# A change to a kernel

A Trainium2 kernel in raw Bass. Each change is traced through the code before it is run; then its result is given, and at the end why.

## The inputs

The reference program's inputs, by name, type and shape:

~~~text
L0_attn_hidden_states: float32 [4, 1024, 256]
L0_attn_Wqa: float32 [256, 192]
L0_attn_Wqb: float32 [192, 2048]
L0_attn_Wkva: float32 [256, 128]
L0_attn_Wkvb: float32 [64, 3072]
L0_attn_Wo: float32 [2048, 256]
L0_ffn_gate_w: float32 [16, 256]
L0_ffn_w_gate_up: float32 [16, 256, 352]
L0_ffn_w_down: float32 [16, 176, 256]
L0_ffn_shared_gate_up: float32 [256, 704]
L0_ffn_shared_down: float32 [352, 256]
~~~

## The kernel

This version passes the check below. Parts that the changes do not touch are left out, as marked.

~~~python
from collections import namedtuple
from contextlib import ExitStack
import numpy as np
import concourse.bass as bass
from concourse import mybir
ALU = mybir.AluOpType
ACT = mybir.ActivationFunctionType
AX_X = mybir.AxisListType.X
F32, F16, BF16 = mybir.dt.float32, mybir.dt.float16, mybir.dt.bfloat16
I32, U32 = mybir.dt.int32, mybir.dt.uint32
ds = bass.ds
P = 128
B, S, D = 4, 1024, 256
H, QL, NOPE, ROPE, VD = 16, 192, 64, 64, 128
C = 64
HD = NOPE + ROPE
TB = S // P
NT = B * TB
KD = D // P
NQ = H * HD
E, I_E, TOPK = 16, 176, 2
SI = 2 * I_E
KE = 88
EPS = 1e-5
LIST = NT * P + P
DUMMY = E * LIST
NMT = (NT * P * TOPK) // P + E
ROW = 2 * D + 2
NY = TOPK * NT * P
# ... lines 30 to 85 left out
        self.eng, self.sem, self.per, self.first, self.n = eng, sem, per, first, 0
# ... lines 87 to 93 left out
def build(nc, x, wqaT, wqb_peT, wqb_nopeT, wkva, wkT, wvT, wo, gateT, wgu, wd, wsg, wsd,
# ... lines 95 to 97 left out
    with ctx:
        def sb(name, shape, dt):
            return ctx.enter_context(nc.sbuf_tensor(name, shape, dt))
        def sem(name):
            return ctx.enter_context(nc.semaphore(name))
        lists = nc.dram_tensor("lists", [DUMMY + P, ROW], F16, kind="Internal").ap()
        y_exp = nc.dram_tensor("y_exp", [NY, D], F32, kind="Internal").ap()
# ... lines 105 to 122 left out
        dense_sb = weights[:, 0:2 * NT * D].bitcast(F32).rearrange("p (t n) -> p t n", t=NT)
# ... lines 124 to 143 left out
        NPE = (H + 1) * ROPE
# ... lines 145 to 147 left out
        qs = work[:, 2 * NPE:2 * NPE + H * HD].bitcast(F16).rearrange("p (s h d) -> p s h d", s=2, h=H)
# ... lines 149 to 153 left out
        pT = sb("pT", [P, 2, 2, 2, 512], F16)
# ... lines 155 to 179 left out
        dest_f = sb("dest_f", [P, TOPK], F32)
# ... lines 181 to 185 left out
        ot = of_ps[:, 0, :].bitcast(F16)
# ... lines 187 to 193 stand in the diff
                   used_ready pads tab_ready tab_made tab_turned gu_amax gu_red gu_scale split
                   m_xT m_xTs m_gu m_gate m_q m_hid m_hi m_lo m_hT m_hTs m_down m_y
                   passed c_w w_exp c_sum c_y0 c_out dense_in""".split()
        s = namedtuple("Signals", names)(*(sem(n) for n in names))
# ... lines 198 to 203 stand in the diff
        stored = [sem(f"stored{k}") for k in range(2)]
        xg_in = [sem(f"xg_in{k}") for k in range(XG)]
        first_free = [sem(f"first_free{k}") for k in range(4)]
        m_out = [sem(f"m_out{k}") for k in range(8)]
        c_loaded = [sem(f"c_loaded{k}") for k in range(8)]
# ... lines 209 to 228 left out
        SPLITS = [
# ... lines 230 to 237 left out
        FIRST = 5
        wgu_v = wgu.rearrange("e (k p) j -> p k e j", k=KD)
        wd_v = wd.rearrange("e (k p) n -> p k e n", p=KE)
        gu_raw = ga.rearrange("p (k e j) -> p k e j", k=KD, e=E)
        d_raw = gb.rearrange("p (k e j) -> p k e j", k=2, e=E)
        gu_w, d_w = work[:, NPE:NPE + 2 * I_E], work[:, NPE + 2 * I_E:NPE + 2 * I_E + D]
        SPLIT_STEPS = 3 * KD
        E4 = 4
# ... lines 246 to 272 left out
        CT = 2
        CB = 8
        NC = NT // CT
        c_in = [carve(q_mem if q < CB // 2 else work, (q % (CB // 2)) * TOPK * CT * D, (TOPK, CT, D), F32)[0] for q in range(CB)]
        cmp_k, _ = carve(x_sb[:, :, :].rearrange("p a n -> p (a n)"), 0, (E, NT), F32)
        w_e, os_at = carve(os_mem, 0, (NT, E), F32)
        w_d, os_at = carve(os_mem, os_at, (NT, E), F32)
# ... lines 280 to 296 left out
        w_s, w_t = xn[:, 0:NT], xn[:, NT:2 * NT]
# ... lines 298 to 303 stand in the diff
        def bank_of(name, n):
            return early_banks[first_use(name, n)[1]] if n < 2 else f_ps
        def released(name, n):
            if n < 2:
                use, k = first_use(name, n)
                return first_free[k], use + 1
            return s.side_free, JOB[name, n] + 1
        def own_wait(eng):
            eng.sem_inc(s.passed, 1)
        block = ctx.enter_context(nc.Block())
        @block.sync
        def _(sp):
            def load(dst, src, done):
                sp.dma_start(dst, src).then_inc(done, 16)
            for e in range(2):
                half = slice(e * NOPE, (e + 1) * NOPE)
# ... lines 320 to 332 left out
            def load_x(m):
                sp.wait_ge(s.ln1_done, 2 * (m - XS + 1))
                sp.dma_start(x_sb[:, m % XS, :], x[m * P:(m + 1) * P, :]).then_inc(xin[m % XS], 16)
# ... lines 336 to 339 left out
            def turn_x(m):
                sp.wait_ge(s.ln1_done, 2 * (m + 1))
                if has(m - 3):
                    sp.wait_ge(s.side_made, JOB["q1", m - 3] + 1)
                sp.dma_start_transpose(xT[:, m % 3].rearrange("p a k n -> p (a k) n"), xs[:, :]).then_inc(s.xT_in, 16)
            def turn_x2(p):
                sp.wait_ge(s.ln2_done, 2 * (p + 1))
                if has(p - 1):
                    sp.wait_ge(s.side_made, JOB["up", p - 1] + 1)
                sp.dma_start_transpose(x2T[:, :, :, :].rearrange("p a k n -> p (a k) n"),
                                       xs2[:, p % 2, 0, 0:2 * D]).then_inc(s.x2T_in, 16)
            def turn_queries(n):
                sp.wait_ge(s.rope_done, n + 1)
                for name in ("q0", "q1"):
                    sp.wait_ge(*released(name, n))
# ... lines 355 to 361 stand in the diff
                if i < 2 and has(n - 2):
# ... lines 363 to 365 left out
            def turn_output(p, hh):
                sp.wait_ge(s.lo_o, 2 * p + hh + 1)
                if p == 0 and hh == 0:
                    sp.wait_ge(s.lo_made, FIRST + 1)
                if has(p - 1):
                    sp.wait_ge(s.side_made, JOB["out", p - 1] + 1)
# ... lines 372 to 378 left out
            def section(t):
# ... lines 380 to 409 left out
                if has(n) and i not in (0, 2, 3):
                    if n < 2 or n % TB > 0:
                        turn_keys(n)
                    turn_queries(n)
                if has(q) and i is not None and i < 4:
                    store_dense(q)
            turn_x(0)
            load_x(2)
# ... lines 418 to 428 stand in the diff
                row = sp.value_load(tab[0:1, 0, ds(n, 1)], min_val=0, max_val=DUMMY)
                sp.dma_start(xg(q, 0, ROW), lists[ds(row, P), :]).then_inc(xg_in[q], 16)
            def early_rows(first, last):
                for n in range(first, last):
# ... lines 433 to 435 left out
            def write_pad(e):
                row = sp.value_load(free_i[0:1, ds(e, 1)], min_val=0, max_val=DUMMY - P)
# ... lines 438 to 473 left out
            with sp.Fori(EARLY // XG + PAD_ROUNDS, NMT // XG) as m:
                for q in range(XG):
# ... lines 476 to 490 stand in the diff
            n = GROUP[i] // 2
# ... lines 492 to 496 left out
        def norm(eng, n, p):
            k0, k1 = (0 if has(n) else 1), (2 if has(p) else 1)
            w = [ln_w[:, a, k0:k1] for a in range(3)]
            var, y, u = w
            st_ = Steps(eng, s.ln_s, LN_STEPS, lambda per, k: per * n + k)
            eng.wait_ge(s.stats, n + 1)
            st_.do(eng.tensor_scalar(var, ln_mv[:, k0:k1, 1], EPS, None, ALU.add))
            st_.do(eng.tensor_scalar(y.bitcast(I32), var.bitcast(I32), -0.5, SEED, ALU.mult, ALU.add))
            for _ in range(NEWTON):
                st_.do(eng.tensor_tensor(u, y, var, ALU.mult))
                st_.do(eng.tensor_tensor(u, u, y, ALU.mult))
                st_.do(eng.tensor_scalar(u, u, -0.5, 1.5, ALU.mult, ALU.add))
                st_.do(eng.tensor_tensor(y, y, u, ALU.mult))
            parts = []
            if has(p):
                if has(p - 2):
                    eng.wait_ge(scattered[p % 2], 16 * TOPK * (p // 2))
                row = xs2[:, p % 2, 0]
                parts.append((1, x1[:, p % 2, :], row[:, 0:D], row[:, D:2 * D], p, s.ln2_done))
            if has(n):
                if n > 0:
                    eng.wait_ge(s.xT_in, 16 * n)
                parts.append((0, x_sb[:, n % XS, :], xs[:, 0:D], xs[:, D:2 * D], n, s.ln1_done))
            for k, src, hi, lo, tile, done in parts:
                eng.tensor_scalar(xn[:, :], src, ln_mv[:, k, 0:1], ln_w[:, 1, k:k + 1], ALU.subtract, ALU.mult).then_inc(xn_s[k], 1)
                eng.wait_ge(xn_s[k], tile + 1)
                eng.tensor_copy(hi, xn[:, :]).then_inc(done, 1)
                eng.wait_ge(done, 2 * tile + 1)
                eng.tensor_tensor(lo, xn[:, :], hi, ALU.subtract).then_inc(done, 1)
                eng.wait_ge(done, 2 * tile + 2)
            eng.sem_inc(s.normed, 1)
# ... lines 528 to 530 left out
        def _(pe_):
# ... lines 532 to 552 left out
            def fold_out(first, last):
                pe_.wait_ge(s.w_o, 16 * 2)
                for pair in range(first, last):
                    if pair >= 2:
                        pe_.wait_ge(s.wo_copied, pair - 1)
                    for h in range(4 * pair, 4 * pair + 4):
                        made = mm(t_ps[h % 2 * C:(h % 2 + 1) * C, pair % 2, h % 4 // 2 * D:][:, 0:D], r_wvT[:, h, :], r_wo[:, h, :],
                                  True, True)
                    made.then_inc(s.wo_made, 1)
            def split_product(o, lhs, rhs, done):
                n = len(done)
                first = True
                for k in done:
                    for a, b in ((0, 0), (0, 1), (1, 0)):
                        last = mm(o, lhs(a, k), rhs(b, k), first, k == done[-1] and a == 1)
                        first = False
# ... lines 569 to 604 left out
            def down(q):
# ... lines 606 to 610 left out
                def rows(k):
                    return min(P, SI - k * P)
# ... lines 613 to 634 left out
            def scores(t, u, h):
# ... lines 636 to 642 stand in the diff
                    c0, c1 = j0 * P, j1 * P
# ... lines 644 to 658 left out
            def turn(t, u, h):
                i, g_ = t % TB, unit_of(t, u)
                L = (i + 1) * P
# ... lines 662 to 668 left out
            def values(t, u):
                i, g_ = t % TB, unit_of(t, u)
                G, U = GROUP[i], units(t)
# ... lines 672 to 714 left out
            for n in range(2):
                if n == 0:
                    pe_.wait_ge(s.lo_made, 1)
                latent(n)
                for k, name in enumerate(FIRST_JOBS[1:]):
                    if n == 0:
                        pe_.wait_ge(s.lo_made, k + 2)
# ... lines 722 to 730 stand in the diff
            values(NT - 1, units(NT - 1) - 1)
            pe_.wait_ge(s.tab_ready, 1)
            gates(NT - 2)
            def xg_transposes(n, q, par, m):
                pe_.wait_ge(xg_in[q], m * 16 + 16)
                for a in range(2):
                    for k in range(KD):
# ... lines 738 to 824 left out
        def _(act):
            def copy(o, i):
                return act.copy(o, i)
            def load(dst, src, done):
                act.dma_start(dst, src).then_inc(done, 16)
# ... lines 830 to 845 left out
            def hi_parts(splits):
                for raw, hi, lo, rows, col in splits:
                    act.activation(hi[0:rows], raw[0:rows], ACT.Copy, scale=winv[0:rows, col:col + 1]).then_inc(s.hi_made, 1)
            def out_weights(first, last):
                for pair in range(first, last):
                    act.wait_ge(s.wo_made, pair + 1)
                    copy(r_out[:, 2 * pair:2 * pair + 2, :].rearrange("p a n -> p (a n)"), t_ps[:, pair % 2, :]).then_inc(s.wo_copied, 1)
            act.wait_ge(s.scales, 1)
            hi_parts(SPLITS[:FIRST])
            def latent_copies(n):
# ... lines 856 to 858 left out
                if n >= KS:
                    act.wait_ge(k_in[n % KS], 16 * (n // KS))
                    act.wait_ge(s.ckv_ready, n - KS + 1)
                bank = bank_of("lat", n)
                copy(pe_of(n)[:, H, :], bank[:, C:2 * C])
                copy(ks_sb[:, n % KS, 0, 0:C], bank[:, 0:C]).then_inc(s.hi_q, 1)
            def rope_copy(n, g):
                act.wait_ge(s.side_made, JOB[f"pe{g}", n] + 1)
                if n > 1 and g == 0:
                    act.wait_ge(s.rope_done, n)
                copy(pe_of(n)[:, 8 * g:8 * g + 8, :],
# ... lines 870 to 882 stand in the diff
            def hidden_hi(q):
                act.wait_ge(s.side_free, JOB["up", q] + 1)
                if q > 0:
                    act.wait_ge(s.hT_in, 16 * q)
                copy(hs[:, 0, 0:SI], hid[:, :]).then_inc(s.hi_h, 1)
# ... lines 888 to 914 left out
            def exps(t, u, h):
                i, par, g_ = t % TB, u % 2, unit_of(t, u)
                G, L = GROUP[i], (i + 1) * P
                if h == 0:
                    act.wait_ge(s.max_ready, g_ + 1)
                if shifted(i, u):
                    half = probs[:, par, h * (G // 2) * L:(h + 1) * (G // 2) * L]
# ... lines 922 to 934 left out
            def exps_ahead(t, k, h):
                if k + 1 < units(t):
                    exps(t, k + 1, h)
                elif has(t + 1):
# ... lines 939 to 949 stand in the diff
                    prob_hi(t, k, 0)
                    side(t, k, 1)
                    exps_ahead(t, k, 0)
                    prob_hi(t, k, 1)
# ... lines 954 to 988 stand in the diff
                act.wait_ge(s.m_xT, n + 1)
                copy(xgT[:, par, :, :, :].rearrange("p a k n -> p (a k n)"), tt[par][:, 0:4 * P]).then_inc(s.m_xTs, 1)
            def expert_gate(n, par):
# ... lines 992 to 994 left out
                copy(m_hs[:, par, 0, :], m_h[:, par, :]).then_inc(s.m_hi, 1)
# ... lines 996 to 1016 left out
            for n in range(EARLY):
# ... lines 1018 to 1022 left out
                if n == 22:
                    for par in range(2):
                        act.wait_ge(stored[par], 16 * NT // 2)
                    act.wait_ge(s.side_made, JOB["down", NT - 1] + 1)
                    load(dense_sb, dense.rearrange("(t p) n -> p t n", p=P), s.dense_in)
                if n == 24:
                    act.wait_ge(s.c_w, 1)
                    act.activation(w_e[:, :, :].rearrange("p t e -> p (t e)"), w_d[:, :, :].rearrange("p t e -> p (t e)"),
                                   ACT.Exp).then_inc(s.w_exp, 1)
                    act.activation(w_t[:, :], w_t[:, :], ACT.Exp).then_inc(s.w_exp, 1)
            with act.Fori(EARLY // XB, NMT // XB - 1) as m:
                for q in range(XB):
# ... lines 1035 to 1046 stand in the diff
            def link(ins):
                link.n += 1
# ... lines 1049 to 1054 left out
            dve.wait_ge(s.c_in, 16 * 9)
# ... lines 1056 to 1061 left out
            dve.tensor_scalar(iota_k_sb[:, :], iota_k_sb[:, :], float(P - 1), None, ALU.add)
            dve.tensor_scalar(first_e[:, :], iota_e_sb[:, :], float(LIST), None, ALU.mult)
            dve.memset(ones_e[:, :], 1.0)
            dve.memset(amax_e[:, :], 0.0)
            link(dve.memset(amax[:, :], 0.0))
# ... lines 1067 to 1073 stand in the diff
                link(dve.tensor_scalar(amax_all[:, cols], amax_all[:, cols], 1e-30, None, ALU.max))
                link(dve.tensor_scalar(wamp[:, cols], amax_all[:, cols], 1.0 / WMAX, None, ALU.mult))
                link(dve.reciprocal(winv[:, cols], wamp[:, cols]))
            def lo_parts(first, last):
                for k in range(first, last):
                    raw, hi, lo, rows, col = SPLITS[k]
                    dve.wait_ge(s.hi_made, k + 1)
                    dve.scalar_tensor_tensor(lo[0:rows], raw[0:rows], winv[0:rows, col:col + 1], hi[0:rows],
                                             ALU.mult, ALU.subtract).then_inc(s.lo_made, 1)
# ... lines 1083 to 1101 left out
            def out_magnitudes():
                for n in range(H // 4):
                    dve.wait_ge(s.wo_copied, n + 1)
                    last = largest(amax_o[:, n:n + 1], r_out[:, 2 * n:2 * n + 2, :].rearrange("p a n -> p (a n)"))
                link(last)
                link(largest(amax[:, A_O:A_O + 1], amax_o[:, 0:H // 4]))
                dve.sem_inc(s.amax_ready, 1)
            def other_scales():
                dve.wait_ge(s.amax_reduced, 2)
                scales(slice(2, 6))
                dve.tensor_scalar(f_out, wamp[:, A_KV:A_KV + 1], wamp[:, A_O:A_O + 1], None, ALU.mult)
                dve.tensor_scalar(f_sgh, wamp[:, A_SG:A_SG + 1], 0.5, None, ALU.mult)
                link(dve.tensor_scalar(f_sd, wamp[:, A_SG:A_SG + 1], wamp[:, A_SG:A_SG + 1], 0.5 / HSCALE, ALU.mult, ALU.mult))
                link(dve.tensor_scalar(f_sd, f_sd, wamp[:, A_SD:A_SD + 1], None, ALU.mult))
# ... lines 1116 to 1126 stand in the diff
                if last == len(PIECES):
                    link(ins)
                    largest(amax[:, A_GU:A_GU + 1], amax_e[:, 0:half])
                    link(largest(amax[:, A_D:A_D + 1], amax_e[:, half:]))
                    dve.sem_inc(s.gu_amax, 1)
            def expert_scales():
# ... lines 1133 to 1137 left out
                dve.sem_inc(s.gu_scale, 1)
            def latent_lo(n):
                dve.wait_ge(s.hi_q, 3 * n + 1)
                dve.tensor_tensor(ks_sb[:, n % KS, 1, 0:C], bank_of("lat", n)[:, 0:C], ks_sb[:, n % KS, 0, 0:C],
                                  ALU.subtract).then_inc(released("lat", n)[0], 1)
            def latent_copy(n):
                dve.wait_ge(*released("lat", n))
                dve.scalar_tensor_tensor(ckv[:, :, n % TB, :], ks_sb[:, n % KS, :, 0:C], 1.0, ks_sb[:, n % KS, :, 0:C], ALU.mult,
                                         ALU.max).then_inc(s.ckv_ready, 1)
# ... lines 1147 to 1154 stand in the diff
                dve.tensor_tensor(pe_n, pe_n, rope_cos(n), ALU.mult).then_inc(s.rot_s, 1)
                dve.wait_ge(s.rot_s, 3 * n + 1)
                dve.tensor_tensor(pe_n, pe_n, rot2, ALU.add).then_inc(s.rot_s, 1)
# ... lines 1158 to 1164 stand in the diff
                half = 2 * p + hh
                if shifted(p % TB, hh):
                    dve.wait_ge(s.sum_done, p // TB + 1)
                dve.reciprocal(rsum[:, :], ssum[:, p % 2, hh * (H // 2):(hh + 1) * (H // 2)]).then_inc(s.o_evs, 1)
                dve.wait_ge(s.o_evs, half + 1)
                if half > 0:
                    dve.wait_ge(s.lo_o, half)
# ... lines 1172 to 1181 left out
            def means(n, p):
                if n > 0:
                    dve.wait_ge(s.normed, n)
                if has(n):
                    dve.wait_ge(xin[n % XS], 16 * (n // XS + 1))
                    last = dve.bn_stats(ln_st[:, 0, 0:6], x_sb[:, n % XS, :])
                if has(p):
                    dve.wait_ge(s.side_free, JOB["out", p] + 1)
                    last = dve.bn_stats(ln_st[:, 1, 0:6], x1[:, p % 2, :])
                last.then_inc(s.stat_s, 1)
                dve.wait_ge(s.stat_s, n + 1)
                if has(n):
                    last = dve.bn_aggr(ln_mv[:, 0, :], ln_st[:, 0, 0:6])
                if has(p):
                    last = dve.bn_aggr(ln_mv[:, 1, :], ln_st[:, 1, 0:6])
                last.then_inc(s.stats, 1)
# ... lines 1198 to 1267 left out
            def maxima(t, u):
                i, par, g_ = t % TB, u % 2, unit_of(t, u)
                G, L = GROUP[i], (i + 1) * P
# ... lines 1271 to 1281 left out
            def half_maxima(t, u):
                i, par, g_ = t % TB, u % 2, unit_of(t, u)
                G = GROUP[i]
# ... lines 1285 to 1296 left out
                if G == 1:
                    last = dve.scalar_tensor_tensor(nmax[:, par, 0:1], smax[:, par, 0:1], smax[:, par, 1:2], f_natt, ALU.max,
# ... lines 1299 to 1312 left out
            def prob_lo(t, u, h):
                w = P * len(half_tiles(t % TB, h))
                dve.wait_ge(s.hi_p, 2 * unit_of(t, u) + h + 1)
                dve.tensor_tensor(pT[:, u % 2, 1, h, 0:w], t_ps[:, h, 0:w], pT[:, u % 2, 0, h, 0:w],
                                  ALU.subtract).then_inc(s.lo_p, 1)
            def shifted_sums(t, u):
                i = t % TB
                G, L = GROUP[i], (i + 1) * P
                dve.tensor_reduce(ssum[:, t % 2, 0:G], probs[:, u % 2, 0:G * L].rearrange("p (g n) -> p g n", g=G),
                                  AX_X, ALU.add).then_inc(s.sum_done, 1)
            means(0, -1)
            means(1, -1)
            means(2, -1)
# ... lines 1326 to 1335 stand in the diff
            rope_sum(1)
            query_lo(1, 0)
            query_lo(1, 1)
# ... lines 1339 to 1351 stand in the diff
            def full_blocks():
                link(dve.scalar_tensor_tensor(cnt[:, :], iota_e_sb[:, :], -float(LIST), used[:, :], ALU.mult, ALU.add))
                link(dve.tensor_tensor(cmp_k[:, :, :], cnt[:, :].unsqueeze(2).broadcast_to([P, E, NT]),
                                       iota_k_sb[:, :].unsqueeze(1).broadcast_to([P, E, NT]), ALU.is_gt))
                link(dve.tensor_reduce(tiles_e[:, :], cmp_k[:, :, :], AX_X, ALU.add))
# ... lines 1357 to 1396 left out
            def section(t):
                for k in range(units(t)):
# ... lines 1399 to 1403 left out
                    if shifted(t % TB, k):
                        shifted_sums(t, k)
# ... lines 1406 to 1416 stand in the diff
                    if (t, k) == (NT - 1, 11):
# ... lines 1418 to 1420 left out
                    if (t, k) == (NT - 1, 14):
# ... lines 1422 to 1428 stand in the diff
            def expert_hidden(n, par):
                dve.wait_ge(s.m_gate, n + 1)
                dve.scalar_tensor_tensor(m_m[:, :], m_g[:, :], 1.0, s_ps[:, par, 0:I_E], ALU.add, ALU.mult).then_inc(s.m_q, 1)
# ... lines 1432 to 1435 left out
                dve.tensor_tensor(m_hs[:, par, 1, :], m_h[:, par, :], m_hs[:, par, 0, :], ALU.subtract).then_inc(s.m_lo, 1)
# ... lines 1437 to 1484 left out
            link(dve.tensor_reduce(w_s[:, :], w_e[:, :, :], AX_X, ALU.add))
# ... lines 1486 to 1503 stand in the diff
                def step(n, ins):
                    ins.then_inc(s.split, 1)
                    pool.wait_ge(s.split, SPLIT_STEPS * e + n)
# ... lines 1507 to 1514 stand in the diff
                    gu, d = (w[:, k, one].rearrange("p e s j -> p s (e j)") for w in (wgu_sb, wd_sb))
                    pool.tensor_tensor(gu_w, raw, winv[:, A_GU:A_GU + 1].broadcast_to([P, 2 * I_E]), ALU.mult)
                    step(3 * k + 1, pool.tensor_tensor(d_w[0:KE], raw_d, winv[0:KE, A_D:A_D + 1].broadcast_to([KE, D]), ALU.mult))
                    pool.tensor_copy(gu[:, 0, :], gu_w)
# ... lines 1519 to 1524 stand in the diff
                    for name in ("lat", "pe0", "pe1"):
                        pool.wait_ge(*released(name, n))
                else:
                    pool.wait_ge(s.side_free, max(JOB["pe1", n], JOB["lat", n]) + 1)
                if n == 1:
                    pool.wait_ge(s.rot_s, 2)
                for k in range(2):
                    sin_b = sin_sb[:, n % TB, k:ROPE:2].unsqueeze(1).broadcast_to([P, H + 1, ROPE // 2])
                    st_.do(pool.tensor_tensor(rot2[:, :, k:ROPE:2], pe_of(n)[:, :, 1 - k:ROPE:2], sin_b, ALU.mult))
                if shares_rope(n):
                    pool.sem_inc(s.rope_s, 4)
                    return
# ... lines 1537 to 1543 stand in the diff
                pool.tensor_tensor(qs[:, 1, :, NOPE:HD], pe[:, 0:H, :], qs[:, 0, :, NOPE:HD], ALU.subtract).then_inc(s.rope_done, 1)
            def out_lo(p, hh):
                pool.wait_ge(s.hi_o, 2 * p + hh + 1)
                pool.tensor_tensor(os_[:, 1, :], o_sb[:, :], os_[:, 0, :], ALU.subtract).then_inc(s.lo_o, 1)
            def hidden_lo(q):
                pool.wait_ge(s.hi_h, q + 1)
                pool.tensor_tensor(hs[:, 1, 0:SI], hid[:, :], hs[:, 0, 0:SI], ALU.subtract).then_inc(s.lo_h, 1)
            def picks(q):
                st_ = Steps(pool, s.pick_s, 3, lambda per, k: per * q + k)
                pool.wait_ge(s.ix_ready, q + 1)
                st_.do(pool.tensor_copy(ixf[:, :], top_ix[:, 0:TOPK]))
                for k in range(TOPK):
                    st_.do(pool.tensor_scalar(pick[:, k, :], iota_e_sb[:, :], ixf[:, k:k + 1], None, ALU.is_equal))
                pool.tensor_tensor(picked[:, :], pick[:, 0, :], pick[:, 1, :], ALU.add).then_inc(s.mask_ready, 1)
            def expert_rows(p):
                row = xs2[:, p % 2]
# ... lines 1560 to 1566 stand in the diff
                pool.wait_ge(s.side_free, JOB["down", q] + 1)
                if has(q - 2):
                    pool.wait_ge(scattered[par], 16 * TOPK * (q // 2))
                pool.tensor_copy(slot[:, par, :], slot_f[:, :]).then_inc(s.slot_done, 1)
                pool.wait_ge(s.slot_done, q + 1)
                for k in range(TOPK):
# ... lines 1573 to 1579 left out
            def section(t):
# ... lines 1581 to 1603 left out
                if i is not None and i >= 4:
# ... lines 1605 to 1620 stand in the diff
                k = q % XB
                pool.wait_ge(s.m_y, n + 2)
                own_wait(pool)
                pool.indirect_dma_start(y_exp, bass.IndirectOffsetOnAxis(xg(q, 2 * D, ROW).bitcast(I32), 0), m_ys[:, k, :],
# ... lines 1625 to 1645 left out
def kernel(**inputs):
# ... lines 1647 to 1658 left out
    arrays = {
# ... lines 1660 to 1671 left out
        "wsd": np.ascontiguousarray(g["L0_ffn_shared_down"]),
        "cos_t": tr(cos.reshape(TB, P, ROPE), 1, 0, 2),
        "sin_t": tr(sin.reshape(TB, P, ROPE), 1, 0, 2),
        "ident": np.eye(P, dtype=np.float32),
        "causal": np.where(k_at > q_at, np.float32(-3e38), np.float32(0)).astype(np.float32),
        "tri": (q_at < k_at).astype(np.float32),
# ... lines 1678 to 1684 stand in the diff
    out = nc.dram_tensor("layer_out", (NT * P, D), F32, kind="ExternalOutput").ap()
# ... lines 1686 to 1688 left out
~~~

## The check

Each version is built for the chip and then run in the instruction-level simulator with its race detector on. The run must end, and the outputs must be finite and agree with the reference within bounds. A version can fail by a data race, a semaphore race, a deadlock, NaN or inf, wrong values, a read of memory that it has not written, or a refusal by the build. The simulator fills memory that was never written with NaN and refuses most reads of bytes that still belong to an earlier tile.

## Change 1, to the kernel above

~~~diff
--- before.py
+++ after.py
@@ -187,7 +187,7 @@
         s_flat = s_ps[:, :, :].rearrange("p a n -> p (a n)")
         names = """c_in w_k zeros w_a w_o w_b c_ready qb_made qb_copied wq_made wq_copied wo_made wo_copied prep
                    amax_ready amax_reduced scales hi_made lo_made w_d
-                   stat_s stats ln_s normed row_s ln1_done xT_in side_made side_free hi_q rope_s rot_s rope_done qT_in ckv_ready
+                   stat_s stats ln_s normed row_s ln1_done xT_in side_made side_free hi_q rope_s rot_s rope_done ckv_ready
                    s_made maxs max_ready exp_done p_made hi_p lo_p pv_made sum_done
                    o_evs o_ready hi_o lo_o oT_in ln2_done x2T_in gate_done hi_h lo_h hT_in
                    lg_done top_s ix_ready pick_s mask_ready slot_s slot_done dense_done
@@ -198,6 +198,7 @@
         w_gu = [sem(f"gate_up_in{k}") for k in range(KD)]
         xin = [sem(f"x_in{k}") for k in range(XS)]
         k_in = [sem(f"keys_in{k}") for k in range(KS)]
+        q_in = [sem(f"queries_in{k}") for k in range(2)]
         x1_in = [sem(f"x1_in{k}") for k in range(2)]
         xn_s = [sem(f"xn_made{k}") for k in range(2)]
         scattered = [sem(f"scattered{k}") for k in range(2)]
@@ -298,6 +299,9 @@
         w_k = xn[:, 2 * NT:4 * NT].rearrange("p (t k) -> p t k", k=TOPK)
         early_pe = [qT[:, k, :, :].rearrange("p a n -> p (a n)").bitcast(F32)[:, 0:NPE].rearrange("p (h r) -> p h r", r=ROPE)
                     for k in range(2)]
+        early_qs = pT[:, :, :, :, :].rearrange("p a b g n -> p (a b g n)").rearrange("p (s h d) -> p s h d", s=2, h=H)
+        def qs_of(n):
+            return early_qs if n == 1 else qs
         def pe_of(n):
             return early_pe[n] if n < 2 else pe
         early_banks = [f_ps, o_ps, t_ps[:, 0, :], t_ps[:, 1, :]]
@@ -355,7 +359,7 @@
                 if has(n - 2):
                     sp.wait_ge(s.s_made, 2 * (unit_of(n - 2, units(n - 2) - 1) + 1))
                 sp.dma_start_transpose(qT[:, n % 2].rearrange("p s (h n) -> p (s h) n", n=P),
-                                       qs.rearrange("p s h d -> p (s h d)")).then_inc(s.qT_in, 16)
+                                       qs_of(n).rearrange("p s h d -> p (s h d)")).then_inc(q_in[n % 2], 16)
             def turn_keys(n):
                 sp.wait_ge(s.rope_done, n + 1)
                 i = n % TB
@@ -418,11 +422,11 @@
             turn_x(1)
             load_x(3)
             turn_x(2)
-            load_x(4)
-            turn_x(3)
             for n in range(2):
                 turn_keys(n)
                 turn_queries(n)
+            load_x(4)
+            turn_x(3)
             for t in range(NT):
                 section(t)
             def expert_rows(n, q):
@@ -476,15 +480,13 @@
                     later_rows(m, q)
             for q in range(XB):
                 sp.wait_ge(m_out[q], 16 * (NMT // XB))
-            def rows(a, first):
-                return a[ds(first, CT * P), :].rearrange("(c p) n -> p c n", p=P)
-            with sp.Fori(0, NC // CB) as m:
-                for q in range(CB):
-                    first = m * (CB * CT * P) + q * CT * P
-                    sp.wait_ge(s.c_sum, m * CB + q + 1)
-                    own_wait(sp)
-                    for k in range(TOPK):
-                        sp.dma_start(c_in[q][:, k], rows(y_exp, first + k * NT * P)).then_inc(c_loaded[q], 16)
+            y_rows = y_exp.rearrange("(k p t) n -> k p t n", k=TOPK, p=P)
+            for j in range(NC):
+                q = j % CB
+                if j >= CB:
+                    sp.wait_ge(s.c_sum, j - CB + 1)
+                for k in range(TOPK):
+                    sp.dma_start(c_in[q][:, k], y_rows[k, :, j * CT:(j + 1) * CT, :]).then_inc(c_loaded[q], 16)
         def halves(i):
             if GROUP[i] == 1:
                 return [[(0, 0, 4)], [(0, 4, i + 1)]]
@@ -636,7 +638,7 @@
                 i = t % TB
                 G, par, L = GROUP[i], u % 2, (i + 1) * P
                 if u == 0 and h == 0:
-                    pe_.wait_ge(s.qT_in, 16 * (t + 1))
+                    pe_.wait_ge(q_in[t % 2], 16 * (t // 2 + 1))
                     pe_.wait_ge(k_in[t % KS], 16 * (t // KS + 1))
                 for g, j0, j1 in halves(i)[h]:
                     base = 1024 * par + s_off(i, g)
@@ -722,9 +724,8 @@
                     project(n, name, columns[name], 512)
             for k in (2, 3):
                 pe_.wait_ge(first_free[k], 2)
-            fold_out(0, 2)
+            fold_out(0, H // 4)
             first_scores(0)
-            fold_out(2, H // 4)
             pe_.wait_ge(s.wo_copied, H // 4)
             for t in range(NT):
                 section(t)
@@ -870,13 +871,13 @@
                      bank_of(f"pe{g}", n).rearrange("p (h r) -> p h r", r=ROPE)).then_inc(released(f"pe{g}", n)[0], 1)
             def query_hi(n, g):
                 act.wait_ge(s.side_made, JOB[f"q{g}", n] + 1)
-                if n > 0 and g == 0:
-                    act.wait_ge(s.qT_in, 16 * n)
-                copy(qs[:, 0, 8 * g:8 * g + 8, 0:NOPE], bank_of(f"q{g}", n).rearrange("p (h r) -> p h r", r=NOPE)).then_inc(s.hi_q, 1)
+                if n > 1 and g == 0:
+                    act.wait_ge(q_in[(n - 1) % 2], 16 * ((n - 1) // 2 + 1))
+                copy(qs_of(n)[:, 0, 8 * g:8 * g + 8, 0:NOPE], bank_of(f"q{g}", n).rearrange("p (h r) -> p h r", r=NOPE)).then_inc(s.hi_q, 1)
             def rope_hi(n):
                 act.wait_ge(s.rot_s, 3 * n + 2)
                 copy(ks_sb[:, n % KS, 0, C:HD], pe_of(n)[:, H, :])
-                copy(qs[:, 0, :, NOPE:HD], pe_of(n)[:, 0:H, :]).then_inc(s.rot_s, 1)
+                copy(qs_of(n)[:, 0, :, NOPE:HD], pe_of(n)[:, 0:H, :]).then_inc(s.rot_s, 1)
             def gate_act(q):
                 act.wait_ge(s.side_made, JOB["gate", q] + 1)
                 act.activation(gate[:, :], f_ps[:, 0:SI], ACT.Tanh, scale=f_sgh).then_inc(s.gate_done, 1)
@@ -939,11 +940,22 @@
                     exps(t + 1, 0, h)
             def prob_hi(t, u, h):
                 g_ = unit_of(t, u)
+                if g_ == 0 and h == 0:
+                    act.wait_ge(q_in[1], 16)
                 if g_ >= 2 and h == 0:
                     act.wait_ge(s.pv_made, g_ - 1)
                 w = P * len(half_tiles(t % TB, h))
                 act.wait_ge(s.p_made, 2 * g_ + h + 1)
                 copy(pT[:, u % 2, 0, h, 0:w], t_ps[:, h, 0:w]).then_inc(s.hi_p, 1)
+            def expert_loads(t, k):
+                if t in (1, 2) and k % t == 0:
+                    e4 = slice(k // t * E4, (k // t + 1) * E4)
+                    load(gu_raw[:, t - 1, e4], wgu_v[:, t - 1, e4], w_gu[t - 1])
+                if t == 3:
+                    e4 = slice(k // 2 * E4, (k // 2 + 1) * E4)
+                    if k == 0:
+                        act.wait_ge(s.lo_made, len(SPLITS))
+                    load(d_raw[0:KE, k % 2, e4], wd_v[:, k % 2, e4], s.w_d)
             def section(t):
                 for k in range(units(t)):
                     side(t, k, 0)
@@ -954,35 +966,31 @@
                     side(t, k, 2)
                     exps_ahead(t, k, 1)
                     side(t, k, 3)
-                    if (t, k) == (0, 0):
-                        load(gu_raw[:, 1], wgu_v[:, 1], w_gu[1])
+                    if (t, k) == (1, 0):
+                        hi_parts(SPLITS[FIRST + 1:FIRST + 2])
                     if (t, k) == (1, 1):
                         hi_parts(SPLITS[FIRST + 2:])
+                    expert_loads(t, k)
                 side(t, units(t), 0)
                 if t == 0:
                     act.wait_ge(s.scales, 2)
-                    hi_parts(SPLITS[FIRST:FIRST + 2])
-                if t == 1:
-                    act.wait_ge(s.lo_made, len(SPLITS))
-                    for k in range(2):
-                        load(d_raw[0:KE, k], wd_v[:, k], s.w_d)
+                    hi_parts(SPLITS[FIRST:FIRST + 1])
             latent_copies(0)
-            load(gu_raw[:, 0], wgu_v[:, 0], w_gu[0])
             rope_copy(0, 0)
             rope_copy(0, 1)
             query_hi(0, 0)
             query_hi(0, 1)
             latent_copies(1)
-            rope_hi(0)
             rope_copy(1, 0)
             rope_copy(1, 1)
-            out_weights(0, 2)
+            rope_hi(0)
             query_hi(1, 0)
             query_hi(1, 1)
+            out_weights(0, 2)
             rope_hi(1)
+            out_weights(2, H // 4)
             exps(0, 0, 0)
             exps(0, 0, 1)
-            out_weights(2, H // 4)
             for t in range(NT):
                 section(t)
             def xg_copy(n, par):
@@ -1035,12 +1043,10 @@
                     expert_round(m, q, m * XB + q)
             for q in range(XB):
                 expert_round(NMT // XB - 1, q, NMT - XB + q)
-            with act.Fori(0, NC // CB) as m:
-                for q in range(CB):
-                    act.wait_ge(s.c_sum, m * CB + q + CB + 1)
-                    first = m * (CB * CT * P) + q * CT * P
-                    act.dma_start(out[ds(first, CT * P), :].rearrange("(c p) n -> p c n", p=P),
-                                  dense_sb[:, ds(m * (CB * CT) + q * CT, CT), :]).then_inc(s.c_out, 16)
+            for j in range(NC):
+                act.wait_ge(s.c_sum, j + 1)
+                act.dma_start(out[j * CT * P:(j + 1) * CT * P, :].rearrange("(c p) n -> p c n", p=P),
+                              dense_sb[:, j * CT:(j + 1) * CT, :]).then_inc(s.c_out, 16)
             act.wait_ge(s.c_out, 16 * NC)
         @block.vector
         def _(dve):
@@ -1067,7 +1073,6 @@
             dve.tensor_scalar(used[:, :], iota_e_sb[:, :], float(LIST), None, ALU.mult)
             dve.sem_inc(s.c_ready, 1)
             dve.sem_inc(s.m_y, 1)
-            dve.sem_inc(s.c_sum, CB)
             def largest(o, src):
                 return dve.tensor_reduce(o, src, AX_X, ALU.max, apply_absolute_value=True)
             def scales(cols):
@@ -1116,11 +1121,10 @@
                 dve.sem_inc(s.scales, 1)
             def expert_magnitudes(first, last):
                 half = KD * E // E4
-                dve.wait_ge(w_gu[0], 16)
-                if last > half // KD:
-                    dve.wait_ge(w_gu[1], 16)
+                for k in range(KD):
+                    dve.wait_ge(w_gu[k], 16 * E // E4)
                 if last > half:
-                    dve.wait_ge(s.w_d, 16 * 2)
+                    dve.wait_ge(s.w_d, 16 * 2 * E // E4)
                 for n in range(first, last):
                     src, rows = PIECES[n]
                     ins = largest(amax_e[0:rows, n:n + 1], src)
@@ -1147,8 +1151,9 @@
             def query_lo(n, g):
                 dve.wait_ge(s.hi_q, 3 * n + 2 + g)
                 hs_ = slice(8 * g, 8 * g + 8)
-                dve.tensor_tensor(qs[:, 1, hs_, 0:NOPE], bank_of(f"q{g}", n).rearrange("p (h r) -> p h r", r=NOPE),
-                                  qs[:, 0, hs_, 0:NOPE], ALU.subtract).then_inc(released(f"q{g}", n)[0], 1)
+                q = qs_of(n)
+                dve.tensor_tensor(q[:, 1, hs_, 0:NOPE], bank_of(f"q{g}", n).rearrange("p (h r) -> p h r", r=NOPE),
+                                  q[:, 0, hs_, 0:NOPE], ALU.subtract).then_inc(released(f"q{g}", n)[0], 1)
             def rope_sum(n):
                 dve.wait_ge(s.rope_s, 6 * n + 6)
                 pe_n = pe_of(n)
@@ -1158,7 +1163,8 @@
             def rope_lo(n):
                 dve.wait_ge(s.rot_s, 3 * n + 3)
                 dve.tensor_tensor(ks_sb[:, n % KS, 1, C:HD], pe_of(n)[:, H, :], ks_sb[:, n % KS, 0, C:HD], ALU.subtract)
-                dve.tensor_tensor(qs[:, 1, :, NOPE:HD], pe_of(n)[:, 0:H, :], qs[:, 0, :, NOPE:HD], ALU.subtract).then_inc(s.rope_done, 1)
+                q = qs_of(n)
+                dve.tensor_tensor(q[:, 1, :, NOPE:HD], pe_of(n)[:, 0:H, :], q[:, 0, :, NOPE:HD], ALU.subtract).then_inc(s.rope_done, 1)
             def out_norm(p, hh):
                 U = units(p)
                 dve.wait_ge(s.pv_made, unit_of(p, (hh + 1) * (U // 2) - 1) + 1)
@@ -1326,10 +1332,9 @@
             first_weights()
             latent_lo(0)
             latent_copy(0)
-            means(3, -1)
             query_lo(0, 0)
+            query_lo(0, 1)
             rope_sum(0)
-            query_lo(0, 1)
             latent_lo(1)
             latent_copy(1)
             rope_lo(0)
@@ -1339,13 +1344,15 @@
             for k in range(4):
                 dve.wait_ge(first_free[k], 3 if k < 2 else 2)
             dve.sem_inc(s.side_free, 2 * len(FIRST_JOBS))
+            rope_lo(1)
+            out_magnitudes()
             maxima(0, 0)
-            rope_lo(1)
             maxima(0, 1)
-            out_magnitudes()
-            SEARCH = {0: {0: (0, 2), 'end': (2, 4)}, 1: {2: (4, 5), 3: (5, 6), 'end': (6, 8)},
-                      2: {1: (8, 9), 3: (9, 10), 5: (10, 11), 7: (11, 12)},
-                      3: {1: (12, 13), 3: (13, 14), 5: (14, 15), 7: (15, 16)}}
+            means(3, -1)
+            other_scales()
+            SEARCH = {4: {1: (0, 1), 4: (1, 2), 7: (2, 3), 10: (3, 4), 13: (4, 5)},
+                      5: {1: (5, 6), 4: (6, 7), 7: (7, 8), 10: (8, 9), 13: (9, 10)},
+                      6: {1: (10, 11), 3: (11, 12), 5: (12, 13), 7: (13, 14), 9: (14, 15), 11: (15, 16)}}
             def search(t, at_):
                 if t in SEARCH and at_ in SEARCH[t]:
                     expert_magnitudes(*SEARCH[t][at_])
@@ -1406,11 +1413,11 @@
                     side(t, k, 2)
                     side(t, k, 3)
                     search(t, k)
-                    if (t, k) == (0, 0):
-                        other_scales()
+                    if (t, k) == (1, 0):
+                        lo_parts(FIRST + 1, FIRST + 2)
                     if (t, k) == (1, 1):
                         lo_parts(FIRST + 2, len(SPLITS))
-                    if (t, k) == (4, 2):
+                    if (t, k) == (7, 2):
                         expert_scales()
                     if (t, k) == (NT - 1, 10):
                         early_blocks()
@@ -1422,7 +1429,7 @@
                         store_table(1, 0, EARLY)
                 side(t, units(t), 0)
                 if t == 0:
-                    lo_parts(FIRST, FIRST + 2)
+                    lo_parts(FIRST, FIRST + 1)
                 search(t, "end")
             for t in range(NT):
                 section(t)
@@ -1486,18 +1493,19 @@
             link(dve.reciprocal(w_k[:, :, 0], w_s[:, :]))
             link(dve.tensor_tensor(w_k[:, :, 1], w_k[:, :, 0], w_t[:, :], ALU.mult))
             dve.wait_ge(s.dense_in, 16)
-            with dve.Fori(0, NC // CB) as m:
-                for q in range(CB):
-                    dve.wait_ge(c_loaded[q], m * 32 + 32)
-                    for k in range(TOPK):
-                        for c in range(CT):
-                            tile = m * (CB * CT) + (q * CT + c)
-                            row = dense_sb[:, ds(tile, 1), :].rearrange("p a n -> p (a n)")
-                            last = dve.scalar_tensor_tensor(row, c_in[q][:, k, c, :], w_k[:, ds(tile, 1), k], row, ALU.mult, ALU.add)
-                        if k == 0:
-                            last.then_inc(s.c_y0, 1)
-                            dve.wait_ge(s.c_y0, m * CB + q + 1)
-                    last.then_inc(s.c_sum, 1)
+            def add_result(j, k):
+                for c in range(CT):
+                    tile = j * CT + c
+                    last = dve.scalar_tensor_tensor(dense_sb[:, tile, :], c_in[j % CB][:, k, c, :], w_k[:, tile, k:k + 1],
+                                                    dense_sb[:, tile, :], ALU.mult, ALU.add)
+                last.then_inc(s.c_sum if k else s.c_y0, 1)
+            for j in range(NC + 1):
+                if j < NC:
+                    dve.wait_ge(c_loaded[j % CB], 32 * (j // CB + 1))
+                    add_result(j, 0)
+                if j > 0:
+                    dve.wait_ge(s.c_y0, j)
+                    add_result(j - 1, 1)
         @block.gpsimd
         def _(pool):
             def split_expert(e):
@@ -1507,8 +1515,8 @@
                 one = slice(e, e + 1)
                 pool.wait_ge(s.gu_scale, 1)
                 for k in range(KD):
-                    pool.wait_ge(w_gu[k], 16)
-                pool.wait_ge(s.w_d, 16 * 2)
+                    pool.wait_ge(w_gu[k], 16 * E // E4)
+                pool.wait_ge(s.w_d, 16 * 2 * E // E4)
                 for k in range(KD):
                     raw = gu_raw[:, k, one, :].rearrange("p e j -> p (e j)")
                     raw_d = d_raw[0:KE, k, one, :].rearrange("p e j -> p (e j)")
@@ -1519,6 +1527,14 @@
                     step(3 * k + 2, pool.tensor_copy(d[0:KE, 0, :], d_w[0:KE]))
                     pool.tensor_tensor(gu[:, 1, :], gu_w, gu[:, 0, :], ALU.subtract)
                     step(3 * k + 3, pool.tensor_tensor(d[0:KE, 1, :], d_w[0:KE], d[0:KE, 0, :], ALU.subtract))
+            def experts_in(t):
+                b, i = divmod(t, TB)
+                if b == 0:
+                    return [0] if i == TB - 1 else []
+                if i < TB // 2:
+                    return []
+                e = 1 + 5 * (b - 1) + i - TB // 2
+                return [e, e + 1] if i == TB - 1 else [e]
             def rope(n):
                 st_ = Steps(pool, s.rope_s, 6, lambda per, k: per * n + k)
                 if n < 2:
@@ -1537,7 +1553,7 @@
                 pool.sem_inc(s.rot_s, 3)
                 st_.do(pool.tensor_tensor(pe, pe, rope_cos(n), ALU.mult))
                 st_.do(pool.tensor_tensor(pe, pe, rot2, ALU.add))
-                pool.wait_ge(s.qT_in, 16 * n)
+                pool.wait_ge(q_in[(n - 1) % 2], 16 * ((n - 1) // 2 + 1))
                 st_.do(pool.tensor_copy(ks_sb[:, n % KS, 0, C:HD], pe[:, H, :]))
                 st_.do(pool.tensor_copy(qs[:, 0, :, NOPE:HD], pe[:, 0:H, :]))
                 pool.tensor_tensor(ks_sb[:, n % KS, 1, C:HD], pe[:, H, :], ks_sb[:, n % KS, 0, C:HD], ALU.subtract)
@@ -1560,7 +1576,7 @@
                 pool.tensor_copy(row[:, 1, 0:2 * D], row[:, 0, 0:2 * D])
                 pool.tensor_copy(row[:, :, 2 * D:ROW].bitcast(I32).rearrange("p k o -> p (k o)"), dest_f[:, :]).then_inc(s.row_s, 1)
                 pool.wait_ge(s.row_s, 2 * p + 1)
-                pool.tensor_scalar(dest_f[:, :], dest_f[:, :], float(P), None, ALU.add).then_inc(s.row_s, 1)
+                pool.tensor_scalar(dest_f[:, :], dest_f[:, :], 1.0, None, ALU.add).then_inc(s.row_s, 1)
                 pool.wait_ge(s.row_s, 2 * p + 2)
             def scatter(q):
                 par = q % 2
@@ -1605,16 +1621,17 @@
                     out_lo(t, 0)
                 if has(q):
                     scatter(q)
-                if t == 3:
+                if t == 6:
                     pool.wait_ge(s.gu_amax, 1)
                     pool.partition_all_reduce(amax_all[:, 6:8], amax[:, 6:8], P, bass.bass_isa.ReduceOp.max).then_inc(s.gu_red, 1)
-                if i is not None and i >= TB // 2:
-                    split_expert((TB // 2) * (t // TB) + i - TB // 2)
-            norm(pool, 3, -1)
+                if i is not None:
+                    for e in experts_in(t):
+                        split_expert(e)
             rope(0)
             rope(1)
             pool.wait_ge(s.amax_ready, 2)
             pool.partition_all_reduce(amax_all[:, 2:6], amax[:, 2:6], P, bass.bass_isa.ReduceOp.max).then_inc(s.amax_reduced, 1)
+            norm(pool, 3, -1)
             for t in range(NT):
                 section(t)
             def send(n, q):
@@ -1678,7 +1695,7 @@
         "iota_e": np.tile(np.arange(E, dtype=np.float32), (P, 1)),
         "iota_k": np.tile((np.arange(NT, dtype=np.float32) * P), (P, 1)),
         "iota_p": np.arange(P, dtype=np.float32)[:, None],
-        "tok_ids": (np.arange(P)[:, None] + np.arange(TOPK)[None, :] * (NT * P)).astype(np.float32),
+        "tok_ids": (np.arange(P)[:, None] * NT + np.arange(TOPK)[None, :] * (NT * P)).astype(np.float32),
     }
     nc = bacc.Bacc("TRN2", target_bir_lowering=False, num_devices=1)
     aps = [nc.dram_tensor(n, a.shape, mb.dt.from_np(a.dtype), kind="ExternalInput").ap() for n, a in arrays.items()]
~~~

### Trace

1. Hunks in order.
- `s.qT_in` goes; `q_in[0..1]` arrive.
- `early_qs` is a view of `pT`; `qs_of(1)` returns it.
- SP: the query transpose signals `q_in[n % 2]`; `load_x(4)`, `turn_x(3)` move behind both early query turns.
- SP combine: unrolled loads from `y_rows`, a `(k p t)` view.
- PE: `scores` waits on `q_in`; all of `fold_out` precedes `first_scores(0)`.
- ACT: `query_hi`, `rope_hi` use `qs_of`; a `q_in[1]` wait in `prob_hi`; loads in quarters; splits 5 and 6 staggered; early order changed; output loop unrolled.
- DVE: the initial `c_sum` of `CB` goes; early order, `SEARCH`, `expert_scales` move; combine pipelined.
- Pool: `experts_in`, reduction at t=6, `norm(3)` later, `dest_f` step 1.0.
- `tok_ids` becomes p*NT + k*NT*P.

2. Shape of `early_qs`: `pT` is [P,2,2,2,512], 4096 F16 elements. The view needs 2*16*128 = 4096. It is contiguous, and all of it is written before the transpose: `query_hi(1,0/1)` fills the hi NOPE half, `rope_hi(1)` the hi ROPE half, `query_lo` and `rope_lo(1)` the two lo halves. `rope_done` reaches 2 on `rope_lo(1)`, and `released(q0/q1, 1)` covers `query_lo`. No unwritten bytes are read.

3. Can `prob_hi` overwrite `pT` while transpose 1 still reads it? The first call has g_=0, h=0 and runs `act.wait_ge(q_in[1], 16)`. Only n=1 gives that semaphore its first 16. Later ACT copies follow that wait; `prob_lo` follows `hi_p`. Does the wait block for ever? Transpose 1 needs `rope_done` 2, which DVE gives before `maxima(0, 0)`. The order holds.

4. Who protects `qs` at n=2? Its reader is now transpose 0, while `query_hi(2,0)` waits for `q_in[1]` >= 16, which is transpose 1. The Trainium skill's DMA page says completion is not FIFO per issuing engine, so that wait alone is not relied on here for transpose 0. A second path exists: `scores(0,0,0)` on PE waits `q_in[0]` >= 16, and `query_hi(2,0)` waits `side_made` of a PE job for tile 2, which belongs to the sections, after `first_scores(0)`. `rope(2)` waits `side_free` of its pe1 and lat jobs, also later PE products. Transpose 0 is complete on either route. At n=3 the wait is `q_in[0]` >= 32, transpose 2 itself, the last reader of `qs`.

5. Counts of `q_in`: t=0 waits q_in[0]>=16, t=1 q_in[1]>=16, t=2 q_in[0]>=32, t=31 q_in[1]>=256. `turn_queries(n)` waits `s_made` of tile n-2, whose scores had waited for the earlier increment on the same semaphore. Two DMAs never share one in flight.

6. Early ACT/DVE order. Ten jobs on four banks give final frees 3,3,2,2, as the DVE wait says, which suggests the order lat, pe0, pe1, q0, q1. ACT now puts `rope_copy(1,*)` before `rope_hi(0)`. pe1 of tile 1 would take bank 3, freed by `query_lo(0,0)`; DVE runs that before `rope_sum(0)`. q0 of tile 1 would take bank 0, freed by `query_lo(0,1)`, also earlier. `latent_lo(1)` needs `hi_q` 4; ACT gives it before `rope_copy(1,0)`. `rope_lo(0)` then waits `rot_s` 3 from `rope_hi(0)`, which needs `rope_sum(0)`'s 2. No cycle. `rope_sum(1)` follows `rope_lo(0)` on DVE, so `rot_s` 4 cannot be met by a mixed count.

7. `fold_out(0, 4)` before the scores: pairs 2 and 3 wait `wo_copied` 1 and 2. ACT does `out_weights(0,2)` after `query_hi(1,1)`, then `rope_hi(1)` (`rot_s` 5 from `rope_sum(1)`), then pairs 2, 3. PE waited `first_free[2]`, `[3]` >= 2, so the `t_ps` banks are drained. DVE: `rope_lo(1)` needs `rope_hi(1)`, before the last pairs; `out_magnitudes` needs four copies, independent of maxima. What memory `r_out` sits in is left out.

8. `norm(3)`: Pool runs rope(0), rope(1), waits `amax_ready` 2 (`out_magnitudes`), reduces, then waits `stats` 4 from `means(3)`. DVE reaches `means(3)` after `maxima(0,1)`, which needs PE scores, hence `q_in[0]`. SP has `turn_queries(0)` before `turn_x(3)`, so nothing there waits for `ln1_done` 8. `other_scales` waits `amax_reduced` 2, ahead of `norm(3)` on Pool. That ring stays open.

9. Expert loads. `SEARCH` keys and the forms of `halves` point to units 2,4,8,8,16,... At t=1, k=0..3 gives quarters 0..3; at t=2, k=0,2,4,6 gives 0..3; at t=3, k=0..7 gives each (k%2, k//2) once. `w_gu` totals 64 each and `w_d` 128, equal to `16 * E // E4` and `16 * 2 * E // E4`. The waits ask for full totals. `gb` is filled after `lo_made` reaches `len(SPLITS)`, which DVE gives at (1,1).

10. Magnitudes: pieces 0..16 each once over t=4,5,6; the last at (6,11) gives `gu_amax`. Pool waits for it after `out_lo(6,0)`; afterwards `expert_scales` at (7,2) needs `gu_red`. `split_expert(0)` at t=7 waits `gu_scale`, given at (7,2). `experts_in` yields 0; 1..5; 6..10; 11..15, ascending, so `SPLIT_STEPS * e + n` counts on. `gu_w` and `d_w` end at column 1088+608=1696, below `qs` at 2176.

11. Splits: hi 5 | 6 | 7.. and lo 5 | 6 | 7.. are paired at end of 0, (1,0), (1,1). `turn_output` needs `lo_made` 6, met at the end of section 0. PE's use of split 6 lies in lines left out; the printed text shows no use before section 1's first unit.

12. Destinations: `dest_f` starts at p*32 + k*4096 and gains 1 per tile, so tile t has p*32+t+k*4096, at most 8191, inside NY=8192. `y_rows[k, p, t]` has the same index. The names agree on both sides.

13. Combine. c_sum starts at 0. SP j=0..7 load freely; j=8 waits 1, set by `add_result(0, 1)`, the last reader of slot 0; j=15 waits 8. DVE j=0: c_loaded[0]>=32, k=0 add; j=1: add (1,0), wait c_y0>=1, add (0,1); j=16: wait 16, add (15,1). j=8 waits 64 on c_loaded[0]. With two loads of 16 per trip and reuse gated, no count mixes. ACT's output j waits j+1, set by tile pair j's final add; later adds touch other tiles. `w_k[:, tile, k:k+1]` is a legal [P,1] scalar. The first loads were ungated before too, because the old start value was CB; `m_out` precedes them in both.

14. Weighing: no fault is met in the printed lines. The riskiest new access is `qs` at n=2, where the named wait watches the other transpose; `pe_.wait_ge(q_in[t % 2], 16 * (t // 2 + 1))` at t=0, ahead of the tile-2 jobs, covers it. The left-out uses of `lo_made` and the place of `r_out` leave some doubt. The forecast is a pass.

Verdict before the run: it passes the check (chance of passing: 80 in 100).

### Result

The version passed the check. It also gave the right result on a Trainium2 chip.

## Why change 1 passed

A near version failed with a semaphore race:

~~~text
SemaphoreRace: SP (I-85) increments semaphore 133:qT_in from 16 to 32 and is not ordered after PE (I-2512)'s wait for it >= 16, which can be met by SP (I-79) (incremented it to 16) and also by this update: on hardware the wait may pass after either.
~~~

From that version to this one (the hunks that bear on the fault; 3 others are left out):

~~~diff
--- before.py
+++ after.py
@@ -199,4 +199,5 @@
         xin = [sem(f"x_in{k}") for k in range(XS)]
         k_in = [sem(f"keys_in{k}") for k in range(KS)]
+        q_in = [sem(f"queries_in{k}") for k in range(2)]
         x1_in = [sem(f"x1_in{k}") for k in range(2)]
         xn_s = [sem(f"xn_made{k}") for k in range(2)]
@@ -359,5 +360,5 @@
                     sp.wait_ge(s.s_made, 2 * (unit_of(n - 2, units(n - 2) - 1) + 1))
                 sp.dma_start_transpose(qT[:, n % 2].rearrange("p s (h n) -> p (s h) n", n=P),
-                                       qs_of(n).rearrange("p s h d -> p (s h d)")).then_inc(s.qT_in, 16)
+                                       qs_of(n).rearrange("p s h d -> p (s h d)")).then_inc(q_in[n % 2], 16)
             def turn_keys(n):
                 sp.wait_ge(s.rope_done, n + 1)
@@ -638,5 +639,5 @@
                 G, par, L = GROUP[i], u % 2, (i + 1) * P
                 if u == 0 and h == 0:
-                    pe_.wait_ge(s.qT_in, 16 * (t + 1))
+                    pe_.wait_ge(q_in[t % 2], 16 * (t // 2 + 1))
                     pe_.wait_ge(k_in[t % KS], 16 * (t // KS + 1))
                 for g, j0, j1 in halves(i)[h]:
@@ -872,5 +873,5 @@
                 act.wait_ge(s.side_made, JOB[f"q{g}", n] + 1)
                 if n > 1 and g == 0:
-                    act.wait_ge(s.qT_in, 16 * n)
+                    act.wait_ge(q_in[(n - 1) % 2], 16 * ((n - 1) // 2 + 1))
                 copy(qs_of(n)[:, 0, 8 * g:8 * g + 8, 0:NOPE], bank_of(f"q{g}", n).rearrange("p (h r) -> p h r", r=NOPE)).then_inc(s.hi_q, 1)
             def rope_hi(n):
~~~

The risk is the first two query transposes. Once `early_qs` gives tile 1 its own buffer, `query_hi` waits for an earlier transpose only `if n > 1 and g == 0`, so nothing printed makes transpose 1 wait for transpose 0 to land: its `s_made` wait starts at `has(n - 2)`. In the kernel before the change `if n > 0 and g == 0` with `act.wait_ge(s.qT_in, 16 * n)` held tile 1's queries until transpose 0 had landed.

The near version kept one `qT_in`. Its message names SP I-85, which takes it from 16 to 32, and PE I-2512, waiting for 16, which I-79 or I-85 can meet. These are most likely transposes 1 and 0 and the wait in `scores(0, 0, 0)`.

`.then_inc(q_in[n % 2], 16)` and `pe_.wait_ge(q_in[t % 2], 16 * (t // 2 + 1))` remove the mixture. The next increment of the same semaphore is tile n's, which waits for the `s_made` of tile n-2, whose scores had waited for the earlier 16.

The rule is in the message, and the Trainium skill's DMA page agrees: a semaphore shared by two DMAs in flight can reach the first one's count before the first has landed. The near version on a chip: not run.

The trace in hindsight. The forecast was right. Step 5 decided it: same-parity transposes are ordered by `s_made`, so "Two DMAs never share one in flight". Step 14 ranked `qs` at n=2 as the riskiest access; the near version's run points to the semaphore count instead.

Step 10 is false in "pieces 0..16 each once": `SEARCH` covers 16 pieces, 0 to 15.

Step 6 guessed the job order, step 9 inferred the unit counts, and steps 4, 7, 8 and 11 lean on left-out bodies such as `first_scores`, `maxima` and the place of `r_out`. The pass settles the open doubts on `lo_made` and `r_out` for the simulator, and the right result on the chip found no harm there.

To carry over. When a buffer is doubled so that two DMAs may be in flight together, check whether the removed wait also kept their increments apart on a shared semaphore; if so, and some wait counts only the earlier increments, each in-flight slot needs its own.
